# A change to a kernel

A Trainium2 kernel in raw Bass. Each change is traced through the code before it is run; then its result is given, and at the end why.

## The inputs

From the reference program:

~~~python
kernel_name = 'mk_adj_seq_d1_adj_r2_b36a2c'
~~~

The reference program's inputs, by name, type and shape:

~~~text
x: float32 [64, 128, 256]
adj: bool [64, 128, 128]
L0_gnn_ln1_g: float32 [256]
L0_gnn_ln1_b: float32 [256]
L0_gnn_ln2_g: float32 [256]
L0_gnn_ln2_b: float32 [256]
L0_gnn_Wq: float32 [256, 256]
L0_gnn_bq: float32 [256]
L0_gnn_Wk: float32 [256, 256]
L0_gnn_bk: float32 [256]
L0_gnn_Wv: float32 [256, 256]
L0_gnn_bv: float32 [256]
L0_gnn_Wo: float32 [256, 256]
L0_gnn_bo: float32 [256]
L0_gnn_W1: float32 [256, 1024]
L0_gnn_b1: float32 [1024]
L0_gnn_W2: float32 [1024, 256]
L0_gnn_b2: float32 [256]
~~~

## The kernel

This version passes the check below.

~~~python
from contextlib import ExitStack
import concourse.bass as bass
from concourse import mybir
F32 = mybir.dt.float32
F32R = mybir.dt.float32r
I32 = mybir.dt.int32
U8 = mybir.dt.uint8
ALU = mybir.AluOpType
ACT = mybir.ActivationFunctionType
P = 128
G = 4
HEADS = 8
EPS = 1e-5
MASKED = 1e30
RSQRT_GUESS = 1597463007.0
NEWTON = 3
RS_PARTS = 1 + NEWTON
RS_STEPS = 5 + 3 * NEWTON
BANK_COLS = 512
TA, TB, WA, WB = 4, 5, 6, 7
XT = 2
UP_BANKS = (WA, WB, TA, TB, 0, 1, 2, 3)
def wait(eng, sem, value):
    if isinstance(value, int) and value <= 0:
        return
    eng.wait_ge(sem, value)
def hold_for(eng, sem, value, passed):
    if isinstance(value, int):
        return wait(eng, sem, value)
    eng.wait_ge(sem, value)
    eng.sem_inc(passed, 1)
def graph_layer(nc, x, adj, ln1_g, ln1_b, ln2_g, ln2_b, Wq, bq, Wk, bk, Wv, bv, Wo, bo, W1, b1, W2, b2, out):
    B, S, H = x.shape
    FF = W1.shape[1]
    NG = B // G
    D = H // HEADS
    KC = H // P
    FC = FF // P
    R = P // D
    TOK = G * P
    SCALE = float(D) ** -0.5
    assert S == P and D == 32 and TOK == BANK_COLS and KC == 2
    with ExitStack() as ctx:
        def sb(name, shape, dt=F32):
            return ctx.enter_context(nc.sbuf_tensor(name, shape, dt))
        def sem(name):
            return ctx.enter_context(nc.semaphore(name))
        ps = ctx.enter_context(nc.psum_tensor("ps", [P, 8, BANK_COLS], F32))
        w_hi = sb("w_hi", [P, 4, KC, H], F32R)
        w_lo = sb("w_lo", [P, 4, KC, H], F32R)
        w1_hi = sb("w1_hi", [P, KC, FF], F32R)
        w1_lo = sb("w1_lo", [P, KC, FF], F32R)
        w2_hi = sb("w2_hi", [P, FC, H], F32R)
        w2_lo = sb("w2_lo", [P, FC, H], F32R)
        stage_a = sb("stage_a", [P, 4, KC, H])
        stage_b = sb("stage_b", [P, KC, FF])
        stage_c = sb("stage_c", [P, FC, H])
        g1c, b1c, g2c, b2c = (sb(n, [P, KC]) for n in ("g1c", "b1c", "g2c", "b2c"))
        bqkv = sb("bqkv", [P, 3, KC])
        bff = sb("bff", [P, FC])
        qkv_bias = sb("qkv_bias", [P, 3, KC])
        ff_bias = sb("ff_bias", [P, FC])
        v_bias_wide = sb("v_bias_wide", [P, KC, P])
        bo_row = sb("bo_row", [P, H])
        b2_row = sb("b2_row", [P, H])
        o_bias_row = sb("o_bias_row", [P, H])
        ident = sb("ident", [P, P])
        x_in = sb("x_in", [P, G, H])
        adj_in = sb("adj_in", [P, G, S], U8)
        mask = sb("mask", [P, G, S])
        x_res = sb("x_res", [P, G, H])
        x_hat = sb("x_hat", [P, G, H])
        xT_hi = sb("xT_hi", [P, KC, TOK], F32R)
        xT_lo = sb("xT_lo", [P, KC, TOK], F32R)
        qT = sb("qT", [P, KC, TOK])
        kT = sb("kT", [P, KC, TOK])
        v_sb = sb("v_sb", [P, G, H])
        masked = sb("masked", [P, 2, HEADS, S])
        row_max = sb("row_max", [P, 2, HEADS])
        neg_max = sb("neg_max", [P, 2, HEADS])
        prob = sb("prob", [P, 2, HEADS, S])
        row_sum = sb("row_sum", [P, 2, HEADS])
        inv_sum = sb("inv_sum", [P, 2, HEADS])
        prob_n = sb("prob_n", [P, 2, HEADS, S])
        pT = sb("pT", [P, HEADS, S])
        oT_hi = sb("oT_hi", [P, KC, P], F32R)
        oT_lo = sb("oT_lo", [P, KC, P], F32R)
        x2 = sb("x2", [P, G, H])
        x2_res = sb("x2_res", [P, G, H])
        x2_hat = sb("x2_hat", [P, G, H])
        x2T_hi = sb("x2T_hi", [P, KC, TOK], F32R)
        x2T_lo = sb("x2T_lo", [P, KC, TOK], F32R)
        h_f32 = sb("h_f32", [P, 2, TOK])
        h_hi = sb("h_hi", [P, FC, TOK], F32R)
        h_lo = sb("h_lo", [P, FC, TOK], F32R)
        y_out = sb("y_out", [P, G, H])
        st = [sb(f"st{n}", [P, G, 6]) for n in (1, 2)]
        mv = [sb(f"mv{n}", [P, G, 2]) for n in (1, 2)]
        neg_mu = [sb(f"neg_mu{n}", [P, G]) for n in (1, 2)]
        rstd = [sb(f"rstd{n}", [P, G]) for n in (1, 2)]
        rs_tmp = [[sb(f"rs_{t}{n}", [P, G]) for t in ("var_eps", "neg_half", "a")] for n in (1, 2)]
        half_bits = sb("half_bits", [P, G], I32)
        wa_in, wb_in, wc_in, vec_in = (sem(n) for n in ("wa_in", "wb_in", "wc_in", "vec_in"))
        x_loaded, adj_loaded, y_stored = (sem(n) for n in ("x_loaded", "adj_loaded", "y_stored"))
        ident_ready, bias_mm, bias_ready, wide_ready, orow_mm, orow_ready, w_ready, fold = (
            sem(n) for n in ("ident_ready", "bias_mm", "bias_ready", "wide_ready", "orow_mm", "orow_ready",
                             "w_ready", "fold"))
        ff_bias_ready = sem("ff_bias_ready")
        pe_xT, pe_qk, pe_v, pe_score, pe_pT, pe_pv, pe_wo, pe_x2T, pe_w1, pe_w2 = (
            sem(n) for n in ("pe_xT", "pe_qk", "pe_v", "pe_score", "pe_pT", "pe_pv", "pe_wo", "pe_x2T",
                             "pe_w1", "pe_w2"))
        xT_hi_ok, qk_ok, exp_ok, x2T_hi_ok, h_f32_ok, h_hi_ok, pT_a_ok, oT_hi_ok = (
            sem(n) for n in ("xT_hi_ok", "qk_ok", "exp_ok", "x2T_hi_ok", "h_f32_ok", "h_hi_ok", "pT_a_ok",
                             "oT_hi_ok"))
        xT_lo_ok, v_ok, max_ok, neg_max_ok, inv_ok, x2T_lo_ok, h_lo_ok, pT_b_ok, oT_lo_ok, x2_ok, y_ok = (
            sem(n) for n in ("xT_lo_ok", "v_ok", "max_ok", "neg_max_ok", "inv_ok", "x2T_lo_ok", "h_lo_ok",
                             "pT_b_ok", "oT_lo_ok", "x2_ok", "y_ok"))
        x2_hat_b_ok = sem("x2_hat_b_ok")
        stats_ok = [sem(f"stats{n}_ok") for n in (1, 2)]
        mv_ok = [sem(f"mv{n}_ok") for n in (1, 2)]
        rs_step = [sem(f"rs_step{n}") for n in (1, 2)]
        prob_n_ok, x_hat_ok, x_res_ok, x2_res_ok, x2_hat_a_ok, mask_ok = (
            sem(n) for n in ("prob_n_ok", "x_hat_ok", "x_res_ok", "x2_res_ok", "x2_hat_a_ok", "mask_ok"))
        pool_passed, dve_passed = sem("pool_passed"), sem("dve_passed")
        block = ctx.enter_context(nc.Block())
        @block.sync
        def _(sp):
            def load_group(i, first_graph):
                wait(sp, x_hat_ok, i * G)
                wait(sp, x_res_ok, i * G)
                wait(sp, mask_ok, i)
                sp.dma_start(x_in[:, :, :], x[bass.ds(first_graph, G)].rearrange("g p d -> p g d")).then_inc(x_loaded, 16)
                sp.dma_start(adj_in[:, :, :], adj[bass.ds(first_graph, G)].rearrange("g p d -> p g d")).then_inc(adj_loaded, 16)
            def store_group(m, first_graph):
                for j in range(G):
                    wait(sp, y_ok, 1 + m * G + (j + 1))
                    sp.dma_start(out[bass.ds(first_graph + j, 1)].rearrange("g p d -> p (g d)"),
                                 y_out[:, j, :]).then_inc(y_stored, 16)
            sp.sem_inc(y_stored, 1)
            sp.sem_inc(y_ok, 1)
            load_group(0, 0)
            for n, w in enumerate((Wq, Wk, Wv, Wo)):
                sp.dma_start(stage_a[:, n, :, :], w.rearrange("(c p) n -> p c n", p=P)).then_inc(wa_in, 16)
            sp.dma_start(stage_b[:, :, :], W1.rearrange("(c p) n -> p c n", p=P)).then_inc(wb_in, 16)
            sp.dma_start(stage_c[:, :, :], W2.rearrange("(c p) n -> p c n", p=P)).then_inc(wc_in, 16)
            load_group(1, G)
            with sp.Fori(1, NG - 1) as i:
                ahead = sp.snap(i * G + G)
                behind = [sp.snap(i * G - G + j) for j in range(G)]
                load_group(i + 1, ahead)
                for j in range(G):
                    sp.wait_ge(y_ok, 1 + i * G - G + (j + 1))
                    sp.dma_start(out[bass.ds(behind[j], 1)].rearrange("g p d -> p (g d)"),
                                 y_out[:, j, :]).then_inc(y_stored, 16)
            store_group(NG - 2, (NG - 2) * G)
            store_group(NG - 1, (NG - 1) * G)
            sp.wait_ge(y_stored, 1 + 16 * B)
        @block.tensor
        def _(pe):
            def split_mm(dst, pairs, before_lo=lambda: None):
                passes = [p for sh, sl, mh, ml in pairs for p in ((sh, mh), (sl, mh))]
                passes += [(sh, ml) for sh, sl, mh, ml in pairs]
                for n, (s, m) in enumerate(passes):
                    if n == 2 * len(pairs):
                        before_lo()
                    last = pe.matmul(dst, s, m, start=(n == 0), stop=(n == len(passes) - 1))
                return last
            def transpose_group(src, bank, done):
                for c in range(KC):
                    for j in range(G):
                        last = pe.transpose(ps[:, bank + c, j * P:(j + 1) * P], src[:, j, c * P:(c + 1) * P], ident[:, :])
                    last.then_inc(done, 1)
            def transpose_x(i):
                wait(pe, x_hat_ok, i * G + G)
                transpose_group(x_hat, XT, pe_xT)
            def q_k(i, products):
                for b in products:
                    n, c = divmod(b, KC)
                    cols = slice(c * P, (c + 1) * P)
                    if b == 0:
                        wait(pe, xT_hi_ok, i * KC + KC)
                        wait(pe, max_ok, i * G * KC)
                    split_mm(ps[:, b, :],
                             [(w_hi[:, n, k, cols], w_lo[:, n, k, cols], xT_hi[:, k, :], xT_lo[:, k, :])
                              for k in range(KC)], lambda: wait(pe, xT_lo_ok, i * KC + KC)).then_inc(pe_qk, 1)
            def values(i, graphs):
                for j in graphs:
                    if j == 0:
                        wait(pe, x2_ok, i * G)
                    if j == 1:
                        wait(pe, y_ok, 1 + i * G - G)
                    rows = slice(j * P, (j + 1) * P)
                    split_mm(ps[:, (WA, WB, TA, TB)[j], 0:H],
                             [(xT_hi[:, k, rows], xT_lo[:, k, rows], w_hi[:, 2, k, :], w_lo[:, 2, k, :])
                              for k in range(KC)]).then_inc(pe_v, 1)
            def scores(i, j):
                if j == 0:
                    wait(pe, qk_ok, i * 4 + 4)
                else:
                    wait(pe, max_ok, i * G * KC + j * KC)
                    if j == 2:
                        wait(pe, h_hi_ok, i * FC)
                rows = slice(j * P, (j + 1) * P)
                for c in range(KC):
                    for r in range(R):
                        part = slice(r * D, (r + 1) * D)
                        last = pe.matmul(ps[:, r, c * P:(c + 1) * P], qT[part, c, rows], kT[part, c, rows],
                                         start=True, stop=True)
                last.then_inc(pe_score, 1)
            def transpose_probs(i, j):
                if j == 0:
                    wait(pe, v_ok, i * G + G)
                    wait(pe, h_hi_ok, i * FC - 4)
                else:
                    wait(pe, oT_hi_ok, i * G + j)
                    wait(pe, oT_lo_ok, i * G + j)
                for c in range(KC):
                    wait(pe, prob_n_ok, i * G * KC + (j * KC + c + 1))
                    for r in range(R):
                        last = pe.transpose(ps[:, TA + c, r * P:(r + 1) * P], prob_n[:, j % 2, c * R + r, :], ident[:, :])
                    last.then_inc(pe_pT, 1)
            def attend(i, j):
                wait(pe, pT_a_ok, i * G + (j + 1))
                wait(pe, pT_b_ok, i * G + (j + 1))
                for c in range(KC):
                    for r in range(R):
                        h = c * R + r
                        last = pe.matmul(ps[r * D:(r + 1) * D, TA, c * P:(c + 1) * P], v_sb[:, j, h * D:(h + 1) * D],
                                         pT[:, h, :], start=True, stop=True)
                last.then_inc(pe_pv, 1)
            def project(i, j):
                wait(pe, oT_hi_ok, i * G + (j + 1))
                wait(pe, oT_lo_ok, i * G + (j + 1))
                wait(pe, x2_ok, i * G + j)
                split_mm(ps[:, WA, 0:H], [(oT_hi[:, k, :], oT_lo[:, k, :], w_hi[:, 3, k, :], w_lo[:, 3, k, :])
                                          for k in range(KC)]).then_inc(pe_wo, 1)
            def mlp_transpose(m, v_read):
                wait(pe, v_ok, v_read)
                wait(pe, x2_hat_a_ok, m * 2 + 2)
                wait(pe, x2_hat_b_ok, m * 2 + 2)
                transpose_group(x2_hat, TA, pe_x2T)
            def mlp_up(m, scores_read):
                wait(pe, x2T_hi_ok, m * KC + KC)
                for f in range(FC):
                    cols = slice(f * P, (f + 1) * P)
                    if f == 4:
                        wait(pe, max_ok, scores_read)
                    split_mm(ps[:, UP_BANKS[f], :],
                             [(w1_hi[:, k, cols], w1_lo[:, k, cols], x2T_hi[:, k, :], x2T_lo[:, k, :])
                              for k in range(KC)], lambda: wait(pe, x2T_lo_ok, m * KC + KC)).then_inc(pe_w1, 1)
            def mlp_down(m, j, half=None):
                rows = slice(j * P, (j + 1) * P)
                passes = [p for f in range(FC) for p in ((h_hi[:, f, rows], w2_hi[:, f, :]),
                                                         (h_hi[:, f, rows], w2_lo[:, f, :]),
                                                         (h_lo[:, f, rows], w2_hi[:, f, :]))]
                first, end = {None: (0, 3 * FC), 0: (0, 3 * FC // 2), 1: (3 * FC // 2, 3 * FC)}[half]
                if first == 0:
                    wait(pe, y_ok, 1 + m * G + j)
                    if j == 0:
                        wait(pe, h_hi_ok, m * FC + 2)
                for n in range(first, end):
                    if j == 0 and n % 3 == 0 and n > 3:
                        wait(pe, h_hi_ok, m * FC + (n // 3 + 1))
                    if j == 0 and n % 3 == 2:
                        wait(pe, h_lo_ok, m * FC + (n // 3 + 1))
                    last = pe.matmul(ps[:, WB, 0:H], *passes[n], start=(n == 0), stop=(n == 3 * FC - 1))
                if end == 3 * FC:
                    last.then_inc(pe_w2, 1)
            def body(i, with_mlp, with_next):
                m = i - 1
                q_k(i, (0,))
                if with_mlp:
                    project(m, G - 1)
                q_k(i, (1, 2, 3))
                values(i, (0, 1))
                scores(i, 0)
                values(i, (2, 3))
                if with_mlp:
                    mlp_transpose(m, i * G + G)
                scores(i, 1)
                if with_mlp:
                    mlp_up(m, i * G * KC + 2 * KC)
                for j in range(G):
                    last = j == G - 1
                    if with_mlp and last:
                        mlp_down(m, j, 0)
                    transpose_probs(i, j)
                    if j >= 1:
                        project(i, j - 1)
                    if with_next and last:
                        transpose_x(i + 1)
                    if with_mlp:
                        mlp_down(m, j, 1 if last else None)
                    attend(i, j)
                    if j + 2 < G:
                        scores(i, j + 2)
            pe.wait_ge(ident_ready, 2)
            transpose_x(0)
            pe.wait_ge(wa_in, 64)
            pe.wait_ge(vec_in, 16 * 10)
            for n in range(3):
                for c in range(KC):
                    for k in range(KC):
                        last = pe.matmul(ps[:, TA, n * KC + c:n * KC + c + 1], stage_a[:, n, k, c * P:(c + 1) * P],
                                         b1c[:, k:k + 1], start=(k == 0), stop=(k == KC - 1))
            last.then_inc(bias_mm, 1)
            pe.wait_ge(wide_ready, 1)
            for k in range(KC):
                last = pe.matmul(ps[:, TB, 0:H], v_bias_wide[:, k, :], stage_a[:, 3, k, :], start=(k == 0), stop=(k == KC - 1))
            last.then_inc(orow_mm, 1)
            pe.wait_ge(w_ready, 7)
            pe.wait_ge(orow_ready, 1)
            body(0, False, True)
            pe.wait_ge(w_ready, 11)
            for f in range(FC):
                for k in range(KC):
                    last = pe.matmul(ps[:, WB, f:f + 1], stage_b[:, k, f * P:(f + 1) * P], b2c[:, k:k + 1],
                                     start=(k == 0), stop=(k == KC - 1))
            last.then_inc(bias_mm, 1)
            pe.wait_ge(ff_bias_ready, 1)
            with pe.Fori(1, NG - 1) as i:
                body(i, True, True)
            body(NG - 1, True, False)
            project(NG - 1, G - 1)
            mlp_transpose(NG - 1, NG * G)
            pe.wait_ge(x2_ok, NG * G)
            pe.wait_ge(y_ok, 1 + (NG - 1) * G)
            mlp_up(NG - 1, NG * G * KC)
            for j in range(G):
                mlp_down(NG - 1, j)
        @block.scalar
        def _(act):
            def copy_T(i, hi, bank, mm_done, done):
                for c in range(KC):
                    wait(act, mm_done, i * KC + (c + 1))
                    act.copy(hi[:, c, :], ps[:, bank + c, :]).then_inc(done, 1)
            def q_k(i):
                for n, dst in enumerate((qT, kT)):
                    for c in range(KC):
                        wait(act, pe_qk, i * 4 + (n * KC + c + 1))
                        act.activation(dst[:, c, :], ps[:, n * KC + c, :], ACT.Identity, bias=qkv_bias[:, n, c:c + 1],
                                       scale=(SCALE, 1.0)[n]).then_inc(qk_ok, 1)
            def exps(i, j, chunks=range(KC)):
                for c in chunks:
                    wait(act, neg_max_ok, i * G * KC + (j * KC + c + 1))
                    for h in range(c * R, (c + 1) * R):
                        last = act.activation(prob[:, j % 2, h, :], masked[:, j % 2, h, :], ACT.Exp,
                                              bias=neg_max[:, j % 2, h:h + 1], accum_out=row_sum[:, j % 2, h:h + 1])
                    last.then_inc(exp_ok, 1)
            def probs_T(i, j):
                wait(act, pe_pT, i * G * KC + (j * KC + 1))
                act.copy(pT[:, 0:R, :], ps[:, TA, :].rearrange("p (h q) -> p h q", h=R)).then_inc(pT_a_ok, 1)
            def attn_hi(i, j):
                wait(act, pe_pv, i * G + (j + 1))
                act.copy(oT_hi[:, :, :], ps[:, TA, 0:KC * P].rearrange("p (c q) -> p c q", c=KC)).then_inc(oT_hi_ok, 1)
            def gelus(m):
                for f in range(FC):
                    wait(act, pe_w1, m * FC + (f + 1))
                    if f >= 2:
                        wait(act, h_lo_ok, m * FC + (f - 1))
                    act.activation(h_f32[:, f % 2, :], ps[:, UP_BANKS[f], :], ACT.Gelu,
                                   bias=ff_bias[:, f:f + 1]).then_inc(h_f32_ok, 1)
                    act.activation(h_hi[:, f, :], ps[:, UP_BANKS[f], :], ACT.Gelu,
                                   bias=ff_bias[:, f:f + 1]).then_inc(h_hi_ok, 1)
            def body(i, with_mlp, with_next):
                q_k(i)
                exps(i, 0, (0,))
                if with_mlp:
                    copy_T(i - 1, x2T_hi, TA, pe_x2T, x2T_hi_ok)
                exps(i, 0, (1,))
                if with_mlp:
                    gelus(i - 1)
                for j in range(G):
                    probs_T(i, j)
                    if j + 1 < G:
                        exps(i, j + 1)
                    elif with_next:
                        copy_T(i + 1, xT_hi, XT, pe_xT, xT_hi_ok)
                    attn_hi(i, j)
            for t, src in ((g1c[:, :], ln1_g), (b1c[:, :], ln1_b), (g2c[:, :], ln2_g), (b2c[:, :], ln2_b), (bqkv[:, 0, :], bq),
                           (bqkv[:, 1, :], bk), (bqkv[:, 2, :], bv), (bff[:, :], b1)):
                act.dma_start(t, src.rearrange("(c p) -> p c", p=P), allow_slow_non_contiguous=True).then_inc(vec_in, 16)
            act.dma_start(bo_row[:, :], bo.partition_broadcast(P)).then_inc(vec_in, 16)
            act.dma_start(b2_row[:, :], b2.partition_broadcast(P)).then_inc(vec_in, 16)
            copy_T(0, xT_hi, XT, pe_xT, xT_hi_ok)
            act.wait_ge(bias_ready, 2)
            body(0, False, True)
            act.wait_ge(ff_bias_ready, 1)
            with act.Fori(1, NG - 1) as i:
                body(i, True, True)
            body(NG - 1, True, False)
            copy_T(NG - 1, x2T_hi, TA, pe_x2T, x2T_hi_ok)
            gelus(NG - 1)
        @block.vector
        def _(dve):
            def stats(ln, i, j, src):
                dve.bn_stats(st[ln][:, j, :], src[:, j, :]).then_inc(stats_ok[ln], 1)
                hold_for(dve, stats_ok[ln], i * G + (j + 1), dve_passed)
                dve.bn_aggr(mv[ln][:, j, :], st[ln][:, j, :]).then_inc(mv_ok[ln], 1)
            def rsqrt_var(ln, i, part):
                step = [0 if part == 0 else 5 + 3 * (part - 1)]
                def link(ins):
                    step[0] += 1
                    ins.then_inc(rs_step[ln], 1)
                    wait(dve, rs_step[ln], i * RS_STEPS + step[0])
                y, (ve, nh, a) = rstd[ln], rs_tmp[ln]
                if part == 0:
                    wait(dve, mv_ok[ln], i * G + G)
                    dve.tensor_scalar(neg_mu[ln][:, :], mv[ln][:, :, 0], -1.0, None, ALU.mult).then_inc(rs_step[ln], 1)
                    step[0] += 1
                    link(dve.tensor_scalar(ve[:, :], mv[ln][:, :, 1], EPS, None, ALU.add))
                    link(dve.tensor_scalar(half_bits[:, :], ve[:, :].bitcast(I32), 1, None, ALU.logical_shift_right))
                    link(dve.tensor_scalar(y[:, :].bitcast(I32), half_bits[:, :], -1.0, RSQRT_GUESS, ALU.mult, ALU.add))
                    link(dve.tensor_scalar(nh[:, :], ve[:, :], -0.5, None, ALU.mult))
                else:
                    link(dve.tensor_tensor(a[:, :], y[:, :], y[:, :], ALU.mult))
                    link(dve.tensor_tensor(a[:, :], a[:, :], nh[:, :], ALU.mult))
                    link(dve.scalar_tensor_tensor(out=y[:, :], in0=a[:, :], scalar=1.5, in1=y[:, :],
                                                  op0=ALU.add, op1=ALU.mult))
            def lo_T(i, lo, hi, bank, hi_ok, done):
                for c in range(KC):
                    wait(dve, hi_ok, i * KC + (c + 1))
                    dve.tensor_tensor(lo[:, c, :], ps[:, bank + c, :], hi[:, c, :], ALU.subtract).then_inc(done, 1)
            def values(i, graphs):
                for j in graphs:
                    wait(dve, pe_v, i * G + (j + 1))
                    dve.tensor_copy(v_sb[:, j, :], ps[:, (WA, WB, TA, TB)[j], 0:H]).then_inc(v_ok, 1)
            def maxima(i, j):
                if j == 0:
                    wait(dve, mask_ok, i + 1)
                hold_for(dve, pe_score, i * G + (j + 1), dve_passed)
                for c in range(KC):
                    for r in range(R):
                        h = c * R + r
                        last = dve.tensor_tensor_reduce(masked[:, j % 2, h, :], ps[:, r, c * P:(c + 1) * P], mask[:, j, :],
                                                        1.0, -3.0e38, ALU.add, ALU.max, row_max[:, j % 2, h:h + 1])
                    last.then_inc(max_ok, 1)
                    wait(dve, max_ok, i * G * KC + (j * KC + c + 1))
                    dve.tensor_scalar(neg_max[:, j % 2, c * R:(c + 1) * R], row_max[:, j % 2, c * R:(c + 1) * R], -1.0, None,
                                      ALU.mult).then_inc(neg_max_ok, 1)
            def inverse(i, j, c):
                wait(dve, exp_ok, i * G * KC + (j * KC + c + 1))
                hs = slice(c * R, (c + 1) * R)
                dve.reciprocal(inv_sum[:, j % 2, hs], row_sum[:, j % 2, hs]).then_inc(inv_ok, 1)
            def probs_T(i, j):
                wait(dve, pe_pT, i * G * KC + (j * KC + KC))
                dve.tensor_copy(pT[:, R:2 * R, :], ps[:, TB, :].rearrange("p (h q) -> p h q", h=R)).then_inc(pT_b_ok, 1)
            def attn_lo(i, j):
                wait(dve, oT_hi_ok, i * G + (j + 1))
                dve.tensor_tensor(oT_lo[:, :, :], ps[:, TA, 0:KC * P].rearrange("p (c q) -> p c q", c=KC),
                                  oT_hi[:, :, :], ALU.subtract).then_inc(oT_lo_ok, 1)
            def residual(i, j):
                wait(dve, pe_wo, i * G + (j + 1))
                if j == 0:
                    wait(dve, x_res_ok, i * G + G)
                    wait(dve, x2_hat_a_ok, i * 2)
                    wait(dve, x2_res_ok, i * G)
                dve.tensor_tensor(x2[:, j, :], ps[:, WA, 0:H], x_res[:, j, :], ALU.add).then_inc(x2_ok, 1)
                wait(dve, x2_ok, i * G + (j + 1))
                stats(1, i, j, x2)
            def x2_hat_b(i):
                wait(dve, pe_x2T, i * KC)
                for j in (2, 3):
                    dve.tensor_scalar(x2_hat[:, j, :], x2[:, j, :], neg_mu[1][:, j:j + 1], rstd[1][:, j:j + 1],
                                      ALU.add, ALU.mult).then_inc(x2_hat_b_ok, 1)
            def gelu_lo(m, meanwhile=lambda f: None):
                for f in range(FC):
                    wait(dve, h_hi_ok, m * FC + (f + 1))
                    dve.tensor_tensor(h_lo[:, f, :], h_f32[:, f % 2, :], h_hi[:, f, :], ALU.subtract).then_inc(h_lo_ok, 1)
                    meanwhile(f)
            def finish(m, j):
                wait(dve, pe_w2, m * G + (j + 1))
                wait(dve, x2_res_ok, m * G + (j + 1))
                wait(dve, y_stored, 1 + m * G * 16)
                dve.tensor_tensor(y_out[:, j, :], ps[:, WB, 0:H], x2_res[:, j, :], ALU.add).then_inc(y_ok, 1)
            def ln1_stats(i, j):
                if j == 0:
                    wait(dve, x_loaded, (i + 1) * 16)
                    wait(dve, x_hat_ok, i * G)
                stats(0, i, j, x_in)
            def next_ln1(i, f):
                if f < RS_PARTS:
                    rsqrt_var(0, i + 1, f)
            def split_mlp_weights():
                dve.wait_ge(wb_in, 16)
                for k in range(KC):
                    dve.tensor_scalar(w1_hi[:, k, :], stage_b[:, k, :], g2c[:, k:k + 1], None, ALU.mult).then_inc(fold, 1)
                dve.wait_ge(wc_in, 16)
                for k in range(2):
                    half = slice(k * FC // 2, (k + 1) * FC // 2)
                    dve.tensor_copy(w2_hi[:, half, :], stage_c[:, half, :]).then_inc(fold, 1)
                dve.wait_ge(fold, 11)
                for k in range(KC):
                    dve.scalar_tensor_tensor(out=w1_lo[:, k, :], in0=stage_b[:, k, :], scalar=g2c[:, k:k + 1],
                                             in1=w1_hi[:, k, :], op0=ALU.mult, op1=ALU.subtract).then_inc(w_ready, 1)
                for k in range(2):
                    half = slice(k * FC // 2, (k + 1) * FC // 2)
                    dve.tensor_tensor(w2_lo[:, half, :], stage_c[:, half, :], w2_hi[:, half, :],
                                      ALU.subtract).then_inc(w_ready, 1)
            def body(i, with_mlp, with_next):
                m = i - 1
                if with_mlp:
                    residual(m, G - 1)
                    for part in range(RS_PARTS):
                        rsqrt_var(1, m, part)
                    x2_hat_b(m)
                values(i, (0, 1))
                maxima(i, 0)
                values(i, (2, 3))
                if with_mlp:
                    lo_T(m, x2T_lo, x2T_hi, TA, x2T_hi_ok, x2T_lo_ok)
                maxima(i, 1)
                for c in range(KC):
                    inverse(i, 0, c)
                if with_next:
                    for j in range(G):
                        ln1_stats(i + 1, j)
                meanwhile = (lambda f: next_ln1(i, f)) if with_next else (lambda f: None)
                if with_mlp:
                    gelu_lo(m, meanwhile)
                else:
                    for f in range(FC):
                        meanwhile(f)
                    split_mlp_weights()
                for j in range(G):
                    last = j == G - 1
                    probs_T(i, j)
                    if j >= 1:
                        residual(i, j - 1)
                    if last:
                        if with_next:
                            lo_T(i + 1, xT_lo, xT_hi, XT, xT_hi_ok, xT_lo_ok)
                        attn_lo(i, j)
                        if with_mlp:
                            finish(m, j)
                    else:
                        inverse(i, j + 1, 0)
                        if with_mlp:
                            finish(m, j)
                        inverse(i, j + 1, 1)
                        attn_lo(i, j)
                    if j + 2 < G:
                        maxima(i, j + 2)
            for j in range(G):
                ln1_stats(0, j)
            for part in range(RS_PARTS):
                rsqrt_var(0, 0, part)
            dve.wait_ge(wa_in, 64)
            dve.wait_ge(vec_in, 16 * 10)
            for n in range(3):
                for k in range(KC):
                    dve.tensor_scalar(w_hi[:, n, k, :], stage_a[:, n, k, :], g1c[:, k:k + 1], None, ALU.mult).then_inc(fold, 1)
            dve.tensor_copy(w_hi[:, 3, :, :], stage_a[:, 3, :, :]).then_inc(fold, 1)
            dve.wait_ge(fold, 7)
            for n in range(3):
                for k in range(KC):
                    dve.scalar_tensor_tensor(out=w_lo[:, n, k, :], in0=stage_a[:, n, k, :], scalar=g1c[:, k:k + 1],
                                             in1=w_hi[:, n, k, :], op0=ALU.mult, op1=ALU.subtract).then_inc(w_ready, 1)
            dve.tensor_tensor(w_lo[:, 3, :, :], stage_a[:, 3, :, :], w_hi[:, 3, :, :], ALU.subtract).then_inc(w_ready, 1)
            lo_T(0, xT_lo, xT_hi, XT, xT_hi_ok, xT_lo_ok)
            dve.wait_ge(bias_mm, 1)
            dve.tensor_tensor(qkv_bias[:, :, :], ps[:, TA, 0:3 * KC].rearrange("p (n c) -> p n c", n=3), bqkv[:, :, :],
                              ALU.add).then_inc(bias_ready, 1)
            dve.wait_ge(bias_ready, 1)
            dve.tensor_copy(v_bias_wide[:, :, :], qkv_bias[:, 2, :].unsqueeze(2).broadcast_to([P, KC, P])).then_inc(wide_ready, 1)
            dve.tensor_scalar(qkv_bias[:, 0, :], qkv_bias[:, 0, :], SCALE, None, ALU.mult).then_inc(bias_ready, 1)
            dve.wait_ge(orow_mm, 1)
            dve.tensor_tensor(o_bias_row[:, :], ps[:, TB, 0:H], bo_row[:, :], ALU.add).then_inc(orow_ready, 1)
            body(0, False, True)
            dve.wait_ge(bias_mm, 2)
            dve.tensor_tensor(ff_bias[:, :], ps[:, WB, 0:FC], bff[:, :], ALU.add).then_inc(ff_bias_ready, 1)
            with dve.Fori(1, NG - 1) as i:
                body(i, True, True)
            body(NG - 1, True, False)
            residual(NG - 1, G - 1)
            for part in range(RS_PARTS):
                rsqrt_var(1, NG - 1, part)
            x2_hat_b(NG - 1)
            lo_T(NG - 1, x2T_lo, x2T_hi, TA, x2T_hi_ok, x2T_lo_ok)
            gelu_lo(NG - 1)
            for j in range(G):
                finish(NG - 1, j)
        @block.gpsimd
        def _(pool):
            def hold(sem, value):
                hold_for(pool, sem, value, pool_passed)
            def make_mask(i):
                hold(adj_loaded, (i + 1) * 16)
                hold(max_ok, i * G * KC)
                nc.gpsimd.tensor_scalar(mask[:, :, :], adj_in[:, :, :], MASKED, -MASKED, ALU.mult, ALU.add).then_inc(mask_ok, 1)
            def apply_ln(ln, i, dst, src, graphs, done):
                hold(rs_step[ln], (i + 1) * RS_STEPS)
                for j in graphs:
                    nc.gpsimd.tensor_scalar(dst[:, j, :], src[:, j, :], neg_mu[ln][:, j:j + 1], rstd[ln][:, j:j + 1],
                                            ALU.add, ALU.mult).then_inc(done, 1)
            def ln1(i):
                hold(pe_xT, i * KC)
                apply_ln(0, i, x_hat, x_in, range(G), x_hat_ok)
            def add_o_bias(i, j):
                wait(pool, x2_ok, i * G + (j - G + 1))
                nc.gpsimd.tensor_tensor(x_res[:, j, :], x_in[:, j, :], o_bias_row[:, :], ALU.add).then_inc(x_res_ok, 1)
            def normalise(i, j):
                for c in range(KC):
                    wait(pool, inv_ok, i * G * KC + (j * KC + c + 1))
                    hs = slice(c * R, (c + 1) * R)
                    nc.gpsimd.tensor_tensor(prob_n[:, j % 2, hs, :], prob[:, j % 2, hs, :],
                                            inv_sum[:, j % 2, hs].unsqueeze(2).broadcast_to([P, R, S]), ALU.mult).then_inc(prob_n_ok, 1)
            def add_b2(i, j):
                wait(pool, x2_ok, i * G + (j + 1))
                wait(pool, y_ok, 1 + i * G + (j - G + 1))
                nc.gpsimd.tensor_tensor(x2_res[:, j, :], x2[:, j, :], b2_row[:, :], ALU.add).then_inc(x2_res_ok, 1)
            def body(i, with_next):
                normalise(i, 0)
                normalise(i, 1)
                if with_next:
                    ln1(i + 1)
                normalise(i, 2)
                add_b2(i, 0)
                if with_next:
                    add_o_bias(i + 1, 0)
                normalise(i, 3)
                if with_next:
                    make_mask(i + 1)
                for j in range(1, G):
                    add_b2(i, j)
                    if with_next:
                        add_o_bias(i + 1, j)
                hold(pe_x2T, i * KC)
                apply_ln(1, i, x2_hat, x2, (0, 1), x2_hat_a_ok)
            nc.gpsimd.memset(ident[:, :], 0.0).then_inc(ident_ready, 1)
            pool.wait_ge(ident_ready, 1)
            nc.gpsimd.affine_select(out=ident[:, :], in_=ident[:, :], compare_op=ALU.not_equal, fill=1.0, base=0,
                                    pattern=[[-1, P]], channel_multiplier=1).then_inc(ident_ready, 1)
            ln1(0)
            make_mask(0)
            pool.wait_ge(orow_ready, 1)
            for j in range(G):
                add_o_bias(0, j)
            body(0, True)
            with pool.Fori(1, NG - 1) as i:
                body(i, True)
            body(NG - 1, False)
_INS = ["x", "adj"] + ["L0_gnn_" + n for n in ("ln1_g", "ln1_b", "ln2_g", "ln2_b", "Wq", "bq", "Wk", "bk", "Wv", "bv",
                                               "Wo", "bo", "W1", "b1", "W2", "b2")]
def kernel(**inputs):
    import numpy as _np
    import concourse.bacc as _bacc
    from concourse import mybir as _mybir
    from concourse.bass_utils import run_bass_kernel_spmd as _run
    nc = _bacc.Bacc("TRN2", target_bir_lowering=False, num_devices=1)
    arrays, args = {}, []
    for name in _INS:
        a = _np.ascontiguousarray(inputs[name])
        arrays[f"in_{name}"] = a
        args.append(nc.dram_tensor(f"in_{name}", a.shape, _mybir.dt.from_np(a.dtype), kind="ExternalInput").ap())
    out = nc.dram_tensor("out_0", arrays["in_x"].shape, _mybir.dt.float32, kind="ExternalOutput").ap()
    graph_layer(nc, *args, out)
    r = _run(nc, [arrays], core_ids=[0])
    return r.results[0]["out_0"]
~~~

## The check

Each version is built for the chip and then run in the instruction-level simulator with its race detector on. The run must end, and the outputs must be finite and agree with the reference within bounds. A version can fail by a data race, a semaphore race, a deadlock, NaN or inf, wrong values, a read of memory that it has not written, or a refusal by the build. The simulator fills memory that was never written with NaN and refuses most reads of bytes that still belong to an earlier tile.

## Change 1, to the kernel above

~~~diff
--- before.py
+++ after.py
@@ -90,7 +90,7 @@
         x2_hat = sb("x2_hat", [P, G, H])
         x2T_hi = sb("x2T_hi", [P, KC, TOK], F32R)
         x2T_lo = sb("x2T_lo", [P, KC, TOK], F32R)
-        h_f32 = sb("h_f32", [P, 2, TOK])
+        h_f32 = sb("h_f32", [P, 4, TOK])
         h_hi = sb("h_hi", [P, FC, TOK], F32R)
         h_lo = sb("h_lo", [P, FC, TOK], F32R)
         y_out = sb("y_out", [P, G, H])
@@ -109,18 +109,18 @@
         pe_xT, pe_qk, pe_v, pe_score, pe_pT, pe_pv, pe_wo, pe_x2T, pe_w1, pe_w2 = (
             sem(n) for n in ("pe_xT", "pe_qk", "pe_v", "pe_score", "pe_pT", "pe_pv", "pe_wo", "pe_x2T",
                              "pe_w1", "pe_w2"))
-        xT_hi_ok, qk_ok, exp_ok, x2T_hi_ok, h_f32_ok, h_hi_ok, pT_a_ok, oT_hi_ok = (
-            sem(n) for n in ("xT_hi_ok", "qk_ok", "exp_ok", "x2T_hi_ok", "h_f32_ok", "h_hi_ok", "pT_a_ok",
+        xT_hi_ok, qk_ok, v_b_ok, exp_ok, x2T_hi_ok, h_f32_ok, pT_a_ok, oT_hi_ok = (
+            sem(n) for n in ("xT_hi_ok", "qk_ok", "v_b_ok", "exp_ok", "x2T_hi_ok", "h_f32_ok", "pT_a_ok",
                              "oT_hi_ok"))
-        xT_lo_ok, v_ok, max_ok, neg_max_ok, inv_ok, x2T_lo_ok, h_lo_ok, pT_b_ok, oT_lo_ok, x2_ok, y_ok = (
-            sem(n) for n in ("xT_lo_ok", "v_ok", "max_ok", "neg_max_ok", "inv_ok", "x2T_lo_ok", "h_lo_ok",
+        xT_lo_ok, v_a_ok, max_ok, neg_max_ok, inv_ok, x2T_lo_ok, h_lo_ok, pT_b_ok, oT_lo_ok, x2_ok, y_ok = (
+            sem(n) for n in ("xT_lo_ok", "v_a_ok", "max_ok", "neg_max_ok", "inv_ok", "x2T_lo_ok", "h_lo_ok",
                              "pT_b_ok", "oT_lo_ok", "x2_ok", "y_ok"))
         x2_hat_b_ok = sem("x2_hat_b_ok")
         stats_ok = [sem(f"stats{n}_ok") for n in (1, 2)]
         mv_ok = [sem(f"mv{n}_ok") for n in (1, 2)]
         rs_step = [sem(f"rs_step{n}") for n in (1, 2)]
-        prob_n_ok, x_hat_ok, x_res_ok, x2_res_ok, x2_hat_a_ok, mask_ok = (
-            sem(n) for n in ("prob_n_ok", "x_hat_ok", "x_res_ok", "x2_res_ok", "x2_hat_a_ok", "mask_ok"))
+        prob_n_ok, x_hat_ok, x_res_ok, x2_res_ok, x2_hat_a_ok, mask_ok, h_hi_ok = (
+            sem(n) for n in ("prob_n_ok", "x_hat_ok", "x_res_ok", "x2_res_ok", "x2_hat_a_ok", "mask_ok", "h_hi_ok"))
         pool_passed, dve_passed = sem("pool_passed"), sem("dve_passed")
         block = ctx.enter_context(nc.Block())
         @block.sync
@@ -199,7 +199,7 @@
                 else:
                     wait(pe, max_ok, i * G * KC + j * KC)
                     if j == 2:
-                        wait(pe, h_hi_ok, i * FC)
+                        wait(pe, h_f32_ok, i * FC)
                 rows = slice(j * P, (j + 1) * P)
                 for c in range(KC):
                     for r in range(R):
@@ -209,8 +209,9 @@
                 last.then_inc(pe_score, 1)
             def transpose_probs(i, j):
                 if j == 0:
-                    wait(pe, v_ok, i * G + G)
-                    wait(pe, h_hi_ok, i * FC - 4)
+                    wait(pe, v_a_ok, i * 2 + 2)
+                    wait(pe, v_b_ok, i * 2 + 2)
+                    wait(pe, h_f32_ok, i * FC - 4)
                 else:
                     wait(pe, oT_hi_ok, i * G + j)
                     wait(pe, oT_lo_ok, i * G + j)
@@ -235,7 +236,7 @@
                 split_mm(ps[:, WA, 0:H], [(oT_hi[:, k, :], oT_lo[:, k, :], w_hi[:, 3, k, :], w_lo[:, 3, k, :])
                                           for k in range(KC)]).then_inc(pe_wo, 1)
             def mlp_transpose(m, v_read):
-                wait(pe, v_ok, v_read)
+                wait(pe, v_b_ok, v_read)
                 wait(pe, x2_hat_a_ok, m * 2 + 2)
                 wait(pe, x2_hat_b_ok, m * 2 + 2)
                 transpose_group(x2_hat, TA, pe_x2T)
@@ -257,7 +258,7 @@
                 if first == 0:
                     wait(pe, y_ok, 1 + m * G + j)
                     if j == 0:
-                        wait(pe, h_hi_ok, m * FC + 2)
+                        wait(pe, h_f32_ok, m * FC + 2)
                 for n in range(first, end):
                     if j == 0 and n % 3 == 0 and n > 3:
                         wait(pe, h_hi_ok, m * FC + (n // 3 + 1))
@@ -276,7 +277,7 @@
                 scores(i, 0)
                 values(i, (2, 3))
                 if with_mlp:
-                    mlp_transpose(m, i * G + G)
+                    mlp_transpose(m, i * 2 + 2)
                 scores(i, 1)
                 if with_mlp:
                     mlp_up(m, i * G * KC + 2 * KC)
@@ -322,7 +323,7 @@
                 body(i, True, True)
             body(NG - 1, True, False)
             project(NG - 1, G - 1)
-            mlp_transpose(NG - 1, NG * G)
+            mlp_transpose(NG - 1, NG * 2)
             pe.wait_ge(x2_ok, NG * G)
             pe.wait_ge(y_ok, 1 + (NG - 1) * G)
             mlp_up(NG - 1, NG * G * KC)
@@ -340,6 +341,10 @@
                         wait(act, pe_qk, i * 4 + (n * KC + c + 1))
                         act.activation(dst[:, c, :], ps[:, n * KC + c, :], ACT.Identity, bias=qkv_bias[:, n, c:c + 1],
                                        scale=(SCALE, 1.0)[n]).then_inc(qk_ok, 1)
+            def values(i):
+                for j in (2, 3):
+                    wait(act, pe_v, i * G + (j + 1))
+                    act.copy(v_sb[:, j, :], ps[:, (WA, WB, TA, TB)[j], 0:H]).then_inc(v_b_ok, 1)
             def exps(i, j, chunks=range(KC)):
                 for c in chunks:
                     wait(act, neg_max_ok, i * G * KC + (j * KC + c + 1))
@@ -356,25 +361,24 @@
             def gelus(m):
                 for f in range(FC):
                     wait(act, pe_w1, m * FC + (f + 1))
-                    if f >= 2:
-                        wait(act, h_lo_ok, m * FC + (f - 1))
-                    act.activation(h_f32[:, f % 2, :], ps[:, UP_BANKS[f], :], ACT.Gelu,
+                    if f >= 4:
+                        wait(act, h_lo_ok, m * FC + (f - 3))
+                    act.activation(h_f32[:, f % 4, :], ps[:, UP_BANKS[f], :], ACT.Gelu,
                                    bias=ff_bias[:, f:f + 1]).then_inc(h_f32_ok, 1)
-                    act.activation(h_hi[:, f, :], ps[:, UP_BANKS[f], :], ACT.Gelu,
-                                   bias=ff_bias[:, f:f + 1]).then_inc(h_hi_ok, 1)
             def body(i, with_mlp, with_next):
                 q_k(i)
-                exps(i, 0, (0,))
+                values(i)
                 if with_mlp:
                     copy_T(i - 1, x2T_hi, TA, pe_x2T, x2T_hi_ok)
-                exps(i, 0, (1,))
+                exps(i, 0)
+                exps(i, 1)
                 if with_mlp:
                     gelus(i - 1)
                 for j in range(G):
                     probs_T(i, j)
-                    if j + 1 < G:
+                    if 1 <= j < G - 1:
                         exps(i, j + 1)
-                    elif with_next:
+                    if j == G - 1 and with_next:
                         copy_T(i + 1, xT_hi, XT, pe_xT, xT_hi_ok)
                     attn_hi(i, j)
             for t, src in ((g1c[:, :], ln1_g), (b1c[:, :], ln1_b), (g2c[:, :], ln2_g), (b2c[:, :], ln2_b), (bqkv[:, 0, :], bq),
@@ -421,10 +425,10 @@
                 for c in range(KC):
                     wait(dve, hi_ok, i * KC + (c + 1))
                     dve.tensor_tensor(lo[:, c, :], ps[:, bank + c, :], hi[:, c, :], ALU.subtract).then_inc(done, 1)
-            def values(i, graphs):
-                for j in graphs:
+            def values(i):
+                for j in (0, 1):
                     wait(dve, pe_v, i * G + (j + 1))
-                    dve.tensor_copy(v_sb[:, j, :], ps[:, (WA, WB, TA, TB)[j], 0:H]).then_inc(v_ok, 1)
+                    dve.tensor_copy(v_sb[:, j, :], ps[:, (WA, WB, TA, TB)[j], 0:H]).then_inc(v_a_ok, 1)
             def maxima(i, j):
                 if j == 0:
                     wait(dve, mask_ok, i + 1)
@@ -466,7 +470,7 @@
             def gelu_lo(m, meanwhile=lambda f: None):
                 for f in range(FC):
                     wait(dve, h_hi_ok, m * FC + (f + 1))
-                    dve.tensor_tensor(h_lo[:, f, :], h_f32[:, f % 2, :], h_hi[:, f, :], ALU.subtract).then_inc(h_lo_ok, 1)
+                    dve.tensor_tensor(h_lo[:, f, :], h_f32[:, f % 4, :], h_hi[:, f, :], ALU.subtract).then_inc(h_lo_ok, 1)
                     meanwhile(f)
             def finish(m, j):
                 wait(dve, pe_w2, m * G + (j + 1))
@@ -504,9 +508,8 @@
                     for part in range(RS_PARTS):
                         rsqrt_var(1, m, part)
                     x2_hat_b(m)
-                values(i, (0, 1))
+                values(i)
                 maxima(i, 0)
-                values(i, (2, 3))
                 if with_mlp:
                     lo_T(m, x2T_lo, x2T_hi, TA, x2T_hi_ok, x2T_lo_ok)
                 maxima(i, 1)
@@ -515,6 +518,8 @@
                 if with_next:
                     for j in range(G):
                         ln1_stats(i + 1, j)
+                for c in range(KC):
+                    inverse(i, 1, c)
                 meanwhile = (lambda f: next_ln1(i, f)) if with_next else (lambda f: None)
                 if with_mlp:
                     gelu_lo(m, meanwhile)
@@ -534,10 +539,12 @@
                         if with_mlp:
                             finish(m, j)
                     else:
-                        inverse(i, j + 1, 0)
+                        if j >= 1:
+                            inverse(i, j + 1, 0)
                         if with_mlp:
                             finish(m, j)
-                        inverse(i, j + 1, 1)
+                        if j >= 1:
+                            inverse(i, j + 1, 1)
                         attn_lo(i, j)
                     if j + 2 < G:
                         maxima(i, j + 2)
@@ -609,9 +616,15 @@
                 wait(pool, x2_ok, i * G + (j + 1))
                 wait(pool, y_ok, 1 + i * G + (j - G + 1))
                 nc.gpsimd.tensor_tensor(x2_res[:, j, :], x2[:, j, :], b2_row[:, :], ALU.add).then_inc(x2_res_ok, 1)
-            def body(i, with_next):
+            def hidden_hi(m):
+                for f in range(FC):
+                    hold(h_f32_ok, m * FC + (f + 1))
+                    nc.gpsimd.tensor_copy(h_hi[:, f, :], h_f32[:, f % 4, :]).then_inc(h_hi_ok, 1)
+            def body(i, with_mlp, with_next):
                 normalise(i, 0)
                 normalise(i, 1)
+                if with_mlp:
+                    hidden_hi(i - 1)
                 if with_next:
                     ln1(i + 1)
                 normalise(i, 2)
@@ -636,10 +649,11 @@
             pool.wait_ge(orow_ready, 1)
             for j in range(G):
                 add_o_bias(0, j)
-            body(0, True)
+            body(0, False, True)
             with pool.Fori(1, NG - 1) as i:
-                body(i, True)
-            body(NG - 1, False)
+                body(i, True, True)
+            body(NG - 1, True, False)
+            hidden_hi(NG - 1)
 _INS = ["x", "adj"] + ["L0_gnn_" + n for n in ("ln1_g", "ln1_b", "ln2_g", "ln2_b", "Wq", "bq", "Wk", "bk", "Wv", "bv",
                                                "Wo", "bo", "W1", "b1", "W2", "b2")]
 def kernel(**inputs):
~~~

### Trace

1. The hunks in order.
- `h_f32` grows from 2 to 4 slots of `TOK`, 4 KiB more per partition.
- Semaphores: `v_ok` splits into `v_a_ok` and `v_b_ok`; `h_hi_ok` moves to another list.
- PE `scores`, j == 2: `h_hi_ok` becomes `h_f32_ok` at i*FC.
- PE `transpose_probs`, j == 0: waits on `v_a_ok`, `v_b_ok`, and `h_f32_ok` at i*FC - 4.
- PE `mlp_transpose`: waits on `v_b_ok`; both callers pass new counts.
- PE `mlp_down`, j == 0: the opening wait becomes `wait(pe, h_f32_ok, m * FC + 2)`.
- ACT: new `values` for graphs 2 and 3 (banks TA, TB); `gelus` loses its `h_hi` activation and uses `f % 4`; `exps(i, 1)` moves before `gelus`.
- DVE: `values` only for 0 and 1; `gelu_lo` reads `f % 4`; `inverse(i, 1, c)` moves before `gelu_lo`.
- Pool: new `hidden_hi` writes `h_hi` from `h_f32` and increments `h_hi_ok`; called after `normalise(i, 1)`, and once at the tail.

2. Space and operands. Weights, stages and activations grow by 4 KiB only. FC = 8 follows from FF = 1024, and `UP_BANKS` has 8 entries. Large buffers in KiB: w 8+8, w1 8+8, w2 8+8, stages 8+8+8 = 72; x_in, x_res, x_hat, xT pair, qT, kT, v_sb at 4 each except xT 4+4: 32; mask 2; masked, prob, prob_n 8 each: 24; pT 4; oT 2; x2 trio 12; x2T 8; h_f32 8; h_hi and h_lo 32; y_out 4. That is 192, and small buffers (rows 3, ident .5, v_bias_wide 1, adj .5, and less) bring about 198, under the 208 usable. `hidden_hi` has both operands in SBUF, so the Trainium skill's bar on GpSimd in PSUM is not touched. ACT `values` reads PSUM and writes SBUF, which is allowed.

3. Value banks. Does `mlp_up` overwrite WA before DVE copies `values(i, 0)`? `mlp_transpose` now waits only for `v_b_ok`. But `scores(i, 1)`, earlier on PE, waits `max_ok` at i*8 + 2, incremented by `maxima(i, 0)`, which DVE runs after `values(i)`; the Trainium skill calls that queue strict FIFO. TA and TB are covered by `v_b_ok` = i*2 + 2, two increments per group; at the tail NG*2 is the same total. For attend, j == 0 of `transpose_probs` waits both counts. Closed.

4. Is `v_sb[:, 2]` overwritten while `attend(i-1, 2)` still reads? ACT waits `pe_v` at i*4 + 3, incremented by PE after those attends. Matmuls complete in program order, so this closes.

5. PSUM reads of the gelus. Each bank is now read once, by the activation that increments `h_f32_ok`. TA and TB are f = 2, 3: count m*8 + 4 = i*8 - 4, as waited. Banks 0..3 are f = 4..7: count i*8, as `scores(i, 2)` waits. WB is f = 1: count m*8 + 2, as `mlp_down` waits. The replaced waits are right for the banks; at i = 0 they are non-positive and skipped.

6. `h_f32` slots. Gelu f = 4 writes slot 0 after `h_lo_ok` = m*8 + 1. That increment comes from DVE's subtract of f = 0, which itself waited `h_hi_ok` = m*8 + 1, so the Pool read of slot 0 is finished too. f = 7 waits m*8 + 4 likewise. For the next group, gelu f = 0 waits `pe_w1`, which follows the PE's `h_lo_ok` wait up to m*8 + 8 in `mlp_down(m, 0)`. Closed.

7. Is there a cycle? Pool enters `hidden_hi(m)` after `normalise(i, 1)`, which needs `inverse(i, 1)`, which needs `exps(i, 1)`, which needs `maxima(i, 1)` and `scores(i, 1)`. On each engine those now precede the gelu work: ACT `exps(i, 1)` before `gelus`, DVE `inverse(i, 1, c)` before `gelu_lo`, PE `scores(i, 1)` before `mlp_up`. `mlp_up` f = 4 needs `max_ok` i*8 + 4, also from `maxima(i, 1)`. Then gelu f, Pool f, DVE f run in chain, with four slots of slack. `ln1(i + 1)` follows on Pool and needs `rs_step` from `next_ln1`, which depends on earlier f only. `exps(i, 2)` on ACT at j = 1 needs `maxima(i, 2)`, at DVE's j = 0 end. No cycle appears.

8. Earlier `exps(i, 1)`: does it overwrite `prob[:, 1]` while `normalise(i-1, 3)` reads? Its `neg_max` traces back to `scores(i, 1)`, after the PE waited `prob_n_ok` for (i-1, 3). `inverse(i, 1)` writing `inv_sum` slot 1 has the same chain. `maxima(i, 3)` overwrites `masked` slot 1 after DVE's `exp_ok` wait in `inverse(i, 1)`. Closed.

9. `h_hi` reads by PE. Who orders the read of `h_hi[:, 0]` after its Pool write? In `mlp_down(m, 0)` the lines are:
`wait(pe, h_f32_ok, m * FC + 2)`, then `if j == 0 and n % 3 == 0 and n > 3: wait(pe, h_hi_ok, ...)`, then `n % 3 == 2: wait(pe, h_lo_ok, ...)`.
By hand: n = 0 has no wait and uses `h_hi[:, 0, rows]`; n = 1 the same; n = 2 waits `h_lo_ok` m*8 + 1, which implies `h_hi` f = 0; n = 3 has n % 3 == 0 but n > 3 is false, so no wait, and it uses `h_hi[:, 1, rows]`; n = 4 the same; n = 5 waits `h_lo_ok` m*8 + 2; n = 6 waits `h_hi_ok` m*8 + 3.
Formerly the opening `h_hi_ok` m*8 + 2 covered f = 0 and 1. Now only the gelu into `h_f32` is proven.

10. Does an earlier PE wait imply the Pool copy? `transpose_probs(i, 0)` waits `h_f32_ok` m*8 + 4 and `prob_n_ok` i*8 + 2. The latter is Pool's `normalise(i, 0)`, before `hidden_hi`. Gelus f = 0..3 wait on no `h_lo_ok`, since `if f >= 4`, so even count 4 says nothing of Pool. `y_ok` 1 + m*4 concerns the previous group. The tail's `mlp_down(NG - 1, 0)` has only `h_f32_ok` m*8 + 2 as well. Nothing orders n = 0, 1, 3, 4 after Pool's writes; the suspicion stands.

11. The reverse direction: Pool's write of `h_hi` against reads by `mlp_down(m-1, 3)` is ordered through `pe_w1`, gelu and `h_f32_ok`. Only read-after-write is open.

12. Weighing. The only fault is in step 9: an unordered Pool write and PE read of `h_hi[:, 0]` and `h_hi[:, 1]`, first at m = 0 in body(1) and in every later group. The missing order holds in the code on every schedule, so a race detector should report it even if the copy lands in time. An early read at m = 0 could also meet unwritten bytes, but that depends on timing. The forecast is a data race on SBUF.

Verdict before the run: it fails with a data race (chance of passing: 4 in 100).

### Result

The version failed with a data race.

~~~text
RaceCondition: Single-core race (core 0)
READ(h_hi) without proper synchronization with prior op WRITE(h_hi) which is Pool instruction #44, but this READ is only synchronized with Pool instructions through #41.
Prior Instruction I-2856 :  PL TensorCopy out=[dt.float32r@h_hi_set:[[4096, 128], [1, 512]]] in=[dt.float32@h_f32_set:[[2048, 128], [1, 512]]]  update:S[h_hi_ok]++1
Current Instruction I-617 :  PE Matmult wait:S[h_f32_ok]>=R[PE_tmp_614] out=[dt.float32@ps_set+3584:[[4096, 128], [1, 256]]] in=[dt.float32r@w2_hi_set:[[2048, 128], [1, 256]], dt.float32r@h_hi_set:[[4096, 128], [1, 128]]] start_tensor_calc=True stop_tensor_calc=False tile_size=(128, 128) tile_position=(0, 0) 
~~~

## Trying a fix

Step 9 already found this fault. I-617 is the PE's first `mlp_down(m, 0)` matmul, waiting only on `h_f32_ok`; I-2856 is Pool's first `hidden_hi` copy, #44, past the covered #41. The opening wait must count `h_hi_ok` again, covering blocks 0 and 1.

~~~diff
--- before.py
+++ after.py
@@ -259,5 +259,5 @@
                     wait(pe, y_ok, 1 + m * G + j)
                     if j == 0:
-                        wait(pe, h_f32_ok, m * FC + 2)
+                        wait(pe, h_hi_ok, m * FC + 2)
                 for n in range(first, end):
                     if j == 0 and n % 3 == 0 and n > 3:
~~~

The wait puts n = 0, 1, 3 and 4 after Pool's first two copies. WB stays covered, because the second copy itself waits for `h_f32_ok` at m*8 + 2. No cycle is added: the PE needed `h_hi_ok` at m*8 + 3 anyway, and those copies depend on `normalise(i, 1)` and gelus issued before it. The remaining risk is a second fault hidden behind this race, in the moved `exps`, `inverse` or `values`; their chains appear closed. Chance of passing: 88 in 100.

The patched version passed the check.

The run confirms that the restored count orders the reads of both blocks, and that no second fault was left in the check; the patched version was not run on a chip. It cures the fault. It gives up one line of the change: n = 0 and 1 read only block 0 of `h_hi`, and n = 2 only block 0 of `h_lo`, yet all three now wait for Pool's copy of block 1 too.

## Why change 1 failed

What decides is that a count proves only the work ordered before its increments: two gelus into `h_f32` prove no Pool copy. In the passing kernel ACT wrote `h_hi`, and the opening wait covered both blocks. The Trainium skill's architecture page agrees: engines run independently, and unsynchronised access to one memory is a real hazard. A chip could therefore read stale `h_hi` (not run).

The trace in hindsight. The forecast was right, and by the right cause. Step 9 decided it by walking n = 0 to 6 against the guard, and step 10 ruled out an indirect order. Step 2 is false in its sums: "That is 192" should be 200 KiB from its own items, and "about 198" should be about 205.8 KiB, still under the usable 208. The pass of the patched version settles, for the simulator, that space suffices, that the new schedule has no deadlock, and that the check finds no second fault.

To carry over. When a wait is retargeted to another semaphore, or a buffer's writer moves to another engine, list every access that the old wait ordered, and find for each the wait that orders it now. Check the first trips that a guard such as `n > 3` skips.
